# A change to a kernel

A Trainium2 kernel in raw Bass. Each change is traced through the code before it is run; then its result is given, and at the end why.

## The inputs

From the reference program:

~~~python
kernel_name = 'mk_decoder_preln_d2_seqx_r4_5f9f77'
~~~

The reference program's inputs, by name, type and shape:

~~~text
x: float32 [8, 112, 512]
ctx_2048: float32 [8, 375, 512]
mask_BxS2_ik0: int32 [8, 375]
mask_BxS2_bk0: bool [8, 375]
L0_attn_wq: float32 [512, 512]
L0_attn_bq: float32 [512]
L0_attn_wk: float32 [512, 512]
L0_attn_bk: float32 [512]
L0_attn_wv: float32 [512, 512]
L0_attn_bv: float32 [512]
L0_attn_wo: float32 [512, 512]
L0_attn_bo: float32 [512]
L0_xattn_Wq: float32 [512, 512]
L0_xattn_bq: float32 [512]
L0_xattn_Wk: float32 [512, 512]
L0_xattn_bk: float32 [512]
L0_xattn_Wv: float32 [512, 512]
L0_xattn_bv: float32 [512]
L0_xattn_Wo: float32 [512, 512]
L0_xattn_bo: float32 [512]
L0_xattn_ln_gamma: float32 [512]
L0_xattn_ln_beta: float32 [512]
L0_xattn_residual_scale: float32 []
L0_ffn_ln1_w: float32 [512]
L0_ffn_ln2_w: float32 [512]
L0_ffn_Wq: float32 [512, 4096]
L0_ffn_Wk: float32 [512, 512]
L0_ffn_Wv: float32 [512, 512]
L0_ffn_Wo: float32 [4096, 512]
L0_ffn_Wr: float32 [512, 32]
L0_ffn_expert_bias: float32 [32]
L0_ffn_Wg: float32 [32, 512, 256]
L0_ffn_Wu: float32 [32, 512, 256]
L0_ffn_Wd: float32 [32, 256, 512]
L0_ffn_Wsg: float32 [512, 256]
L0_ffn_Wsu: float32 [512, 256]
L0_ffn_Wsd: float32 [256, 512]
L1_attn_Wq: float32 [512, 512]
L1_attn_Wk: float32 [512, 512]
L1_attn_Wv: float32 [512, 512]
L1_attn_Wo: float32 [512, 512]
L1_attn_learnable_bias: float32 [32, 256]
L1_attn_softmax_offset: float32 [32]
L1_xattn_norm_w: float32 [512]
L1_xattn_wq: float32 [512, 512]
L1_xattn_wk: float32 [512, 512]
L1_xattn_wv: float32 [512, 512]
L1_xattn_wo: float32 [512, 512]
L1_xattn_wg: float32 [512, 512]
L1_ffn_w_gate: float32 [2048, 512]
L1_ffn_w_up: float32 [2048, 512]
L1_ffn_w_down: float32 [512, 2048]
~~~

## The kernel

This version passes the check below. Parts that the changes do not touch are left out, as marked.

~~~python
from collections import namedtuple
from contextlib import ExitStack, contextmanager
import numpy as np
import concourse.bass as bass
from concourse import mybir
F32 = mybir.dt.float32
F32R = mybir.dt.float32r
BF16 = mybir.dt.bfloat16
I32 = mybir.dt.int32
U8 = mybir.dt.uint8
ALU = mybir.AluOpType
ACT = mybir.ActivationFunctionType
AX_X = mybir.AxisListType.X
P = 128
B, S, D = 8, 112, 512
KC = D // P
T = B * S
NH = 2
HB = B // NH
HT = T // NH
# ... lines 21 to 26 left out
E_MOE, TOPK, EI = 32, 8, 256
NC = EI // P
NP_ = 3
HP = P // 2
# ... lines 31 to 34 left out
NR = 4
# ... lines 36 to 43 left out
HR = D + E_MOE
EW = 2 * KC * EI + NC * D
FFN = 2048
NG = 4
GQ = 8
# ... lines 49 to 70 left out
NROW = _at
# ... lines 72 to 81 left out
class Early:
# ... lines 83 to 91 left out
    def split_high(self, act, loaded, hi_done):
        act.wait_ge(loaded, 16 * len(self.raws))
        for raw, hi in zip(self.raws, self.his):
            act.activation(hi, raw, ACT.Copy).then_inc(hi_done, 1)
# ... lines 96 to 102 left out
class Norm:
    def __init__(self, nc, g, name, src, kind, eps2=0.0, w=None, keep=None, rows=None, ready=0, loads=(),
                 arrived=None):
        self.loads, self.arrived = loads, arrived
# ... lines 107 to 113 stand in the diff
        self.ahead, self.first = (), None
        (self.stats_done, self.aggr_done, self.var_done, self.rstd_done, self.h_done, self.ssq_done, self.ms_done,
         self.rrms_done, self.y_done, self.tr_done, self.hi_done, self.lo_done, self.early_in, self.early_hi,
         self.early_lo) = map(sem, ("stats", "aggr", "var", "rstd", "h", "ssq", "ms", "rrms", "y", "tr", "hi", "lo",
                                    "early_in", "early_hi", "early_lo"))
    def begin(self, ctx, early, ahead=(), first=None):
        ctx.enter_context(self.stack)
        self.early, self.ahead, self.first = early, ahead, first
# ... lines 122 to 127 left out
    def moments(self, dve, b):
        dve.wait_ge(self.stats_done, b + 1)
        dve.bn_aggr(self.mv[:, b, :], self.g.stats[:, b, :]).then_inc(self.aggr_done, 1)
        dve.wait_ge(self.aggr_done, b + 1)
        dve.tensor_scalar(self.var[:, b:b + 1], self.mv[:, b, 1:2], 1e-5, None, ALU.add).then_inc(self.var_done, 1)
    def roots(self, pool, b):
        power, one = self.g.const("power")[0:S, 0:1], slice(b, b + 1)
        rstd, ssq, ms, rrms = (t[:, one] for t in (self.rstd, self.ssq, self.ms, self.rrms))
        pool.wait_ge(self.var_done, b + 1)
        pool.tensor_tensor(rstd, self.var[:, one], power, ALU.pow).then_inc(self.rstd_done, 1)
        if self.kind == "ln_rms":
            pool.wait_ge(self.rstd_done, b + 1)
            pool.tensor_tensor(ssq, rstd, rstd, ALU.mult).then_inc(self.ssq_done, 1)
            pool.wait_ge(self.ssq_done, 2 * b + 1)
            pool.tensor_tensor(ssq, ssq, self.mv[:, b, 1:2], ALU.mult).then_inc(self.ssq_done, 1)
            pool.wait_ge(self.ssq_done, 2 * b + 2)
            pool.tensor_scalar(ms, ssq, self.eps2, None, ALU.add).then_inc(self.ms_done, 1)
            pool.wait_ge(self.ms_done, b + 1)
            pool.tensor_tensor(rrms, ms, power, ALU.pow).then_inc(self.rrms_done, 1)
    def rows(self, dve, b):
        dve.wait_ge(self.rstd_done, b + 1)
        dve.tensor_scalar(self.h[:, b, :], self.src[:, b, :], self.mv[:, b, 0:1], self.rstd[:, b:b + 1],
                          ALU.subtract, ALU.mult).then_inc(self.h_done, 1)
        if self.kind == "ln_rms":
            dve.wait_ge(self.rrms_done, b + 1)
            dve.wait_ge(self.h_done, b + 1)
            dve.scalar_tensor_tensor(self.y[:, b, :], self.h[:, b, :], self.rrms[:, b:b + 1], self.w,
                                     ALU.mult, ALU.mult).then_inc(self.y_done, 1)
# ... lines 156 to 201 left out
    def gpsimd(self, pool):
# ... lines 203 to 209 left out
        pool.tensor_tensor(self.rstd[:, :], self.var[:, :], self.g.const("power")[0:S, :], ALU.pow).then_inc(self.rstd_done, 1)
        self.early.split_low(pool, self.early_hi, self.early_lo)
    def scalar(self, act):
        g = self.g
        def transposed_high(b):
            act.wait_ge(self.tr_done, b + 1)
            act.activation(g.hT_hi[:, :, b * S:(b + 1) * S], g.bank[b][:, 0:KC * S].rearrange("p (k s) -> p k s", k=KC),
                           ACT.Copy).then_inc(self.hi_done, 1)
        if self.arrived:
            pieces = len(self.early.raws)
            act.wait_ge(self.arrived, 16 * pieces)
            for b in range(B):
                if b < pieces:
                    act.activation(self.early.his[b], self.early.raws[b], ACT.Copy).then_inc(self.early_hi, 1)
# ... lines 224 to 227 left out
        self.early.split_high(act, self.early_in, self.early_hi)
        for b in range(2, B):
            transposed_high(b)
    def transposes(self, pe, at, to):
        g, ready = self.g, self.h_done if self.kind == "ln" else self.y_done
        if self.first and at == 0:
            pe.wait_ge(self.first.consts_in, 16)
        for b in range(at, to):
            pe.wait_ge(ready, b + 1)
            for k in range(KC):
                t = pe.transpose(g.bank[b][:, k * S:(k + 1) * S], self.y[:, b, k * P:(k + 1) * P],
                                 g.const("ident")[0:S, 0:S])
            t.then_inc(self.tr_done, 1)
def mm3(pe, out, w_hi, w_lo, x_hi, x_lo, first, last):
    pe.matmul(out, w_hi, x_hi, start=first, stop=False)
# ... lines 243 to 249 stand in the diff
        sem = ctx.enter_context(semaphores(nc, name))
        raw, w_hi, w_lo = weights
        if also:
# ... lines 253 to 255 left out
        if early:
            early_in, early_hi, early_lo = map(sem, ("early_in", "early_hi", "early_lo"))
        raw_in = [sem("raw_in0"), sem("raw_in1")]
        hi_done, lo_done, mm_done, out_done = map(sem, ("hi", "lo", "mm", "out"))
# ... lines 260 to 287 left out
        def _(sp):
# ... lines 289 to 296 left out
            if spill:
                sp.dma_start(spill[1], spill[0]).then_inc(spill[2], 16)
# ... lines 299 to 315 left out
        def _(act):
            def split_high(i, u):
                act.wait_ge(raw_in[u], 16 * i)
                act.activation(w_hi[:, u, :], raw[:, u, :], ACT.Copy).then_inc(hi_done, 1)
            def also_part(i):
                return also_raw[:, bass.ds(i * AW, AW)] if also_arrived else also_raw[:, :]
            def body(i, last):
                if value and last:
                    act.wait_ge(v_in, 16)
                    act.activation(v_hi[:, :, :], v_raw[:, :, :], ACT.Copy).then_inc(v_hi_done, 1)
                for u in range(2):
# ... lines 327 to 329 left out
                    for t in range(NH if rope and not near else 0):
                        r = 2 * u + t
                        act.wait_ge(mm_done, done_by(i, r))
                        act.wait_ge(out_done, 4 * i + r + 1)
                        act.activation(turned[0:64, r, :], g.bank[r][64:P, 0:HT], ACT.Copy).then_inc(swap_done, 1)
                        act.activation(turned[64:P, r, :], g.bank[r][0:64, 0:HT], ACT.Copy).then_inc(swap_done, 1)
                if also:
# ... lines 337 to 340 left out
                    act.activation(also_all_hi[:, bass.ds(i * AW, AW)], also_part(i), ACT.Copy).then_inc(also_hi, 1)
# ... lines 342 to 344 left out
            if early and not early.reuses:
                early.split_high(act, early.arrived or early_in, early_hi)
            if early and early.reuses:
                act.wait_ge(mm_done, 2 * M)
                early.split_high(act, early_in, early_hi)
            if parts:
                act.wait_ge(spill[2], 16)
# ... lines 352 to 357 stand in the diff
                    act.activation(v_out[:, b, :], g.bank[4 + b % 4][0:S, :], ACT.Sigmoid).then_inc(v_done, 1)
        @block.gpsimd
        def _(pool):
            norm.gpsimd(pool)
            pool.sem_inc(lo_done, 2)
            if value and hd == 16:
# ... lines 364 to 368 left out
            def body(i, last):
                if value and last:
# ... lines 371 to 391 left out
        def _(dve):
            norm.vector(dve)
            dve.sem_inc(out_done, 4)
            if needs:
                dve.wait_ge(needs, 16)
            def body(i, last):
                for u in range(2):
                    for t in range(NH):
# ... lines 400 to 409 left out
                        elif bias is not None:
                            dve.tensor_scalar(dst, g.bank[r][:, 0:HT], bias[:, 2 * i + u:2 * i + u + 1] if isinstance(i, int) else
                                              bias[:, bass.ds(2 * i + u, 1)], scale or 1.0,
                                              ALU.add, ALU.mult).then_inc(out_done, 1)
                        else:
                            dve.tensor_scalar(dst, g.bank[r][:, 0:HT], scale or 1.0, None,
                                              ALU.mult).then_inc(out_done, 1)
                    if rope:
                        for t in range(NH):
# ... lines 419 to 421 left out
                            dve.tensor_tensor(out[:, 2 * i + u, t * HT:(t + 1) * HT], cosd[:, r, :], turned[:, r, :],
                                              ALU.add).then_inc(out_done, 1)
# ... lines 424 to 428 left out
            if value:
                for b in range(B if heads is not None else 0):
                    dve.wait_ge(v_mm, b + 1)
                    src = g.bank[4 + b % 4][0:S, :]
                    if parts:
                        dve.wait_ge(part_done, b + 1)
                        dve.tensor_tensor(parts[1](b), src, parts[0](b).bitcast(F32), ALU.subtract).then_inc(v_done, 1)
# ... lines 436 to 445 left out
        def _(pe):
# ... lines 447 to 454 left out
            for t in range(NH):
                pe.wait_ge(norm.lo_done, HB * (t + 1))
                for u in range(2):
                    pe.wait_ge(norm.early_lo, u + 1)
                    unit(0, u, t)
                    if t == 0 and u == 0:
                        norm.transposes(pe, norm.front, B)
            with pe.Fori(1, M // 2) as i:
                for u in range(2):
                    pe.wait_ge(lo_done, 2 * i + u + 1)
                    for t in range(NH):
                        pe.wait_ge(out_done, 4 * i + 2 * u + t + 1)
                        unit(i, u, t)
            if value:
                pe.wait_ge(v_lo_done, 1)
                for b in range(B):
                    if b >= 4:
                        pe.wait_ge(v_done, b - 3)
                    for k in range(KC):
                        x = mm3(pe, g.bank[4 + b % 4][0:S, :], g.hT_hi[:, k, b * S:(b + 1) * S],
# ... lines 475 to 481 stand in the diff
    NK = S + 1 if sink is not None else S
    with ExitStack() as ctx:
        def sb(n, shape, dt=F32):
            return ctx.enter_context(nc.sbuf_tensor(f"{name}_{n}", shape, dt))
# ... lines 486 to 490 left out
        pT = sb("pT", [NK, 4, 4, S])
        r_few = sb("r_few", [P, S])
# ... lines 493 to 499 stand in the diff
        ps_s, ps_t, ps_o, ps_y = g.bank[0:4], g.bank[4:6], g.bank[6], g.bank[7]
        (wo_in, q_done, s_done, sr_done, top_done, sub_done, exp_done, t_done, pT_done, pv_done, few_done, rT_mm,
         r_done, oT_done, y_done, add_done, bo_done, sink_set) = map(sem, (
# ... lines 503 to 505 left out
        assert nc.sbuf_base <= (GATE_AT if sink is not None else ROWS_AT) - PAIR
        block = ctx.enter_context(nc.Block())
        def head_rows(j):
            return slice(HD * j, HD * (j + 1))
        def rounds(n):
            if SG == 1:
# ... lines 512 to 519 left out
        def _(pool):
# ... lines 521 to 527 left out
            if sink is not None:
                pool.tensor_copy(s_rows[:, :, :, :, S], sink.rearrange("p (g j h) -> p g j h", g=2, j=4)).then_inc(sink_set, 1)
            for n in range(N):
                if n >= SG + 2 and (n - 2) % SG == 0:
                    following.roots(pool, (n - 2) // SG - 1)
                for j in range(4):
                    if sink is not None and n == 0 and j == 0:
# ... lines 535 to 538 left out
            for b in range((N - 3) // SG, B - 1):
                following.roots(pool, b)
        @block.scalar
        def _(act):
            def take_q(b):
# ... lines 544 to 550 stand in the diff
                act.activation(p_rows[:, n % 2, j], p_rows[:, n % 2, j], ACT.Exp).then_inc(exp_done, 1)
            def turned(n, j):
                act.wait_ge(t_done, 4 * n + j + 1)
                if n:
                    act.wait_ge(pv_done, n)
                act.activation(pT[:, j], ps_t[j % 2][0:NK, 0:4 * S].rearrange("p (h s) -> p h s", h=4), ACT.Copy
                               ).then_inc(pT_done, 1)
            def inverses(b):
                act.wait_ge(rT_mm, b + 1)
                if b:
                    act.wait_ge(oT_done, b)
# ... lines 562 to 568 stand in the diff
            for n in range(N):
                for j in range(4):
                    turned(n, j)
                if n + 1 < N:
                    for j in range(4):
# ... lines 574 to 581 stand in the diff
                dve.wait_ge(s_done, n + 1)
                if n >= 2:
                    dve.wait_ge(sub_done, 4 * (n - 2) + j + 1)
                dve.scalar_tensor_tensor(s_rows[:, n % 2, j, :, 0:S],
                                         ps_s[j][0:S, 0:4 * S].rearrange("p (h s) -> p h s", h=4), scale,
                                         bias(n % SG, j), ALU.mult, ALU.add).then_inc(sr_done, 1)
                dve.wait_ge(sr_done, 4 * n + j + 1)
                dve.tensor_reduce(top[:, n % 2, j, :], s_rows[:, n % 2, j], AX_X, ALU.max).then_inc(top_done, 1)
            def few_inverses(b):
                dve.wait_ge(pv_done, SG * (b + 1))
                if b:
                    dve.wait_ge(rT_mm, b)
                dve.reciprocal(r_few[:, :], ps_y[:, 0:S]).then_inc(few_done, 1)
            def heads_out(b):
                dve.wait_ge(pv_done, SG * (b + 1))
                dve.wait_ge(r_done, b + 1)
# ... lines 598 to 601 left out
            def add(b):
# ... lines 603 to 605 left out
                dve.tensor_tensor(x[:, b, :], ps_y[0:S, :], x[:, b, :], ALU.add).then_inc(add_done, 1)
# ... lines 607 to 611 left out
            if bias_in:
                dve.wait_ge(bias_in, 16)
# ... lines 614 to 618 left out
            for n in range(N):
# ... lines 620 to 628 left out
                if ends:
                    if b:
                        following.rows(dve, b - 1)
# ... lines 632 to 634 left out
        def _(pe):
            def scores(n):
                b = n // SG
# ... lines 638 to 648 stand in the diff
                pe.wait_ge(exp_done, 4 * n + j + 1)
                if 4 * n + j >= 2:
                    pe.wait_ge(pT_done, 4 * n + j - 1)
                for r in range(4):
                    t = pe.transpose(ps_t[j % 2][0:NK, r * S:(r + 1) * S], p_rows[:, n % 2, j, r, :],
                                     g.const("ident")[0:S, 0:S])
                t.then_inc(t_done, 1)
            def values(n):
                b = n // SG
                pe.wait_ge(pT_done, 4 * n + 4)
                if n % SG == 0 and b:
                    pe.wait_ge(oT_done, b)
                for r, (c, i) in enumerate(rounds(n)):
                    for j in range(4):
                        at = HD * ((4 * c + j) * SG + i)
# ... lines 664 to 700 left out
def cross_attention(nc, g, name, x, qT, ctx_dram, context, w_hi, w_lo, wo_dram, kind, k_bias=None, v_bias=None,
# ... lines 702 to 704 left out
    clip = kind == "clip"
    with ExitStack() as ctx:
        def sb(n, shape, dt=F32):
            return ctx.enter_context(nc.sbuf_tensor(f"{name}_{n}", shape, dt))
# ... lines 709 to 715 left out
        r_T = sb("r_T", [P, KC, S])
# ... lines 717 to 721 left out
        if clip:
            s_clip = sb("s_clip", [CW, 4, CK, S])
            p_sum = sb("p_sum", [CW, 2, 4, S])
            part_sum, p_sum_done, ones_done = map(sem, ("part_sum", "p_sum", "ones"))
# ... lines 726 to 730 left out
            clip_done, beta_done, st_done, mv_done, var_done, rstd_done, sc_done = map(
                sem, ("clip", "beta", "st", "mv", "var", "rstd", "sc"))
# ... lines 733 to 741 left out
        ps_s, ps_kv, ps_o, ps_y = g.bank[0:4], g.bank[4:6], g.bank[6], g.bank[7]
        assert nc.sbuf_base <= (ROWS_AT if clip else GATE_AT - 4 * EW)
        block = ctx.enter_context(nc.Block())
        def by_head(ap):
            return ap.rearrange("p (c s) -> p c s", s=S)
# ... lines 747 to 755 left out
        def _(pool):
# ... lines 757 to 760 left out
            def root(b):
                pool.wait_ge(var_done, b + 1)
                pool.tensor_tensor(rstd[:, :], var[:, :], g.const("power")[0:S, 0:1], ALU.pow).then_inc(rstd_done, 1)
            def chunk_sum(b, c):
# ... lines 765 to 767 left out
                if n >= 2:
                    pool.wait_ge(ones_done, n - 1)
# ... lines 770 to 775 left out
            for b in range(B):
                if clip:
# ... lines 778 to 785 left out
                    pool.tensor_tensor(x[:, b, :], x[:, b, :], norm.beta, ALU.add).then_inc(beta_done, 1)
                    if b:
                        following.roots(pool, b - 1)
# ... lines 789 to 798 stand in the diff
                pool.tensor_copy(r_wide[:, :, :], r_den[:, :].unsqueeze(2).broadcast_to([S, H, HD])
                                 ).then_inc(wide_done, 1)
        @block.scalar
        def _(act):
            def split_high(b):
# ... lines 804 to 806 left out
                act.activation(c_hi[b % 2][:, :, :], c_raw[:, :, :], ACT.Copy).then_inc(c_hi_done, 1)
            def exponent(b, h):
                n = H * b + h
                if clip:
# ... lines 811 to 826 left out
        def _(dve):
# ... lines 828 to 857 left out
            def turned(b, h):
# ... lines 859 to 862 left out
                dve.tensor_copy(pT[:, h // 4 % 2, h % 4], by_head(ps_s[h % 4][0:CW, 0:CK * S])).then_inc(pT_done, 1)
            def inverse(b):
                dve.wait_ge(exp_done, H * (b + 1))
                if b:
                    dve.wait_ge(wide_done, b)
                dve.reciprocal(r_den[:, :], den[:, b % 2, :]).then_inc(rd_done, 1)
# ... lines 869 to 881 stand in the diff
                dve.tensor_tensor(oT[:, :, :], by_head(ps_o[:, 0:KC * S]), r_T[:, :, :], ALU.mult).then_inc(oT_done, 1)
            def rows_of(b):
                dve.wait_ge(y_done, b + 1)
                if clip:
                    dve.scalar_tensor_tensor(y_rows[:, :], ps_y[0:S, :], norm.rs, norm.bo_rs,
                                             ALU.mult, ALU.add).then_inc(rows_done, 1)
                else:
                    dve.tensor_tensor(y_rows[:, :], ps_y[0:S, :], gate[:, b, :], ALU.mult).then_inc(rows_done, 1)
            def add(b):
                dve.wait_ge(rows_done, b + 1)
                if clip:
# ... lines 893 to 901 left out
            def finish(b):
                if clip:
                    dve.wait_ge(sc_done, b + 1)
                    dve.wait_ge(rstd_done, b + 1)
                    dve.wait_ge(beta_done, b + 1)
                    dve.scalar_tensor_tensor(x[:, b, :], scaled[:, :], rstd[:, 0:1], x[:, b, :], ALU.mult, ALU.add
# ... lines 908 to 915 stand in the diff
                for j in range(4):
                    clip_scores(b, j)
                keys_values(b + 1, 0)
                keys_values(b + 1, 1)
                if b:
                    rows_of(b - 1)
# ... lines 922 to 939 stand in the diff
                    inverse(b - 1)
                for h in range(4):
# ... lines 942 to 951 left out
                    top(b, h)
                if b:
# ... lines 954 to 961 stand in the diff
                turned(b, 6)
                turned(b, 7)
                keys_values(b + 1, 2)
# ... lines 965 to 970 stand in the diff
                    keys_values(b + 1, 2 * c)
            for m in range(UN):
                keys_values(0, m)
            for b in range(B):
                if clip:
                    clip_batch(b)
                else:
                    max_batch(b)
# ... lines 979 to 985 stand in the diff
        @block.tensor
        def _(pe):
# ... lines 988 to 1008 left out
            def head_rows(j):
                return slice(HD * j, HD * (j + 1))
# ... lines 1011 to 1040 left out
            def values(b, c):
# ... lines 1042 to 1045 left out
                if clip:
# ... lines 1047 to 1050 left out
                for kc in range(CK):
                    for j in range(4):
                        o = pe.matmul(ps_o[head_rows(j), at], v[:, b % 2, kc, HD * (4 * c + j):HD * (4 * c + j + 1)],
                                      pT[:, c % 2, j, kc, :], start=(kc == 0), stop=(kc == CK - 1))
                o.then_inc(pv_done, 1)
# ... lines 1056 to 1063 stand in the diff
                d.then_inc(ones_done, 1)
            def spread(b):
                pe.wait_ge(wide_done, b + 1)
                if b:
                    pe.wait_ge(rows_done, b)
                for c in range(KC):
                    r = pe.matmul(ps_y[:, c * S:(c + 1) * S], r_wide[:, 4 * c:4 * c + 4, :], g.const("ident")[0:S, 0:S],
                                  start=True, stop=True)
                r.then_inc(rT_mm, 1)
            def out_rows(b):
                pe.wait_ge(oT_done, b + 1)
                for k in range(KC):
                    y = pe.matmul(ps_y[0:S, :], oT[:, k, :], wo[:, k, :], start=(k == 0), stop=(k == KC - 1))
# ... lines 1077 to 1130 left out
def group_attention(nc, g, name, x2, q, kT, v_parts, weights, wq_dram, wo_dram, rope, causal, refill):
# ... lines 1132 to 1136 left out
    scale = float(P) ** -0.5
    with ExitStack() as ctx:
        def sb(n, shape, dt=F32):
            return ctx.enter_context(nc.sbuf_tensor(f"{name}_{n}", shape, dt))
# ... lines 1141 to 1154 left out
        ps_st, ps_q, ps_o, ps_y = g.bank[0:2], g.bank[2:4], g.bank[4:6], g.bank[6:8]
        raw_in = [sem("raw_in0"), sem("raw_in1")]
        (wh_done, wl_done, qm_done, swap_done, sin_done, cos_done, q_done) = map(sem, (
# ... lines 1158 to 1197 left out
        def _(pool):
# ... lines 1199 to 1214 left out
            def probabilities(n, u):
                pool.wait_ge(r_done, 2 * n + u + 1)
# ... lines 1217 to 1239 left out
        def _(act):
            def split_high(i):
# ... lines 1242 to 1245 left out
                act.activation(w_hi[:, i % 2, :], raw[:, i % 2, :], ACT.Copy).then_inc(wh_done, 1)
            def swap(i):
# ... lines 1248 to 1250 left out
                if i >= 2:
                    act.wait_ge(q_done, i - 1)
                act.activation(turned[0:64, i % 2, :], ps_q[i % 2][64:P, 0:HT], ACT.Copy).then_inc(swap_done, 1)
                act.activation(turned[64:P, i % 2, :], ps_q[i % 2][0:64, 0:HT], ACT.Copy).then_inc(swap_done, 1)
            def output_weights(grp):
                for p in range(4):
# ... lines 1257 to 1261 left out
                    act.activation(wo_hi[:, piece(p)], wo_raw[:, piece(p)], ACT.Copy).then_inc(woh_done, 1)
# ... lines 1263 to 1265 left out
            def turned_rows(n, u):
# ... lines 1267 to 1269 left out
                act.activation(pT_hi[:, u], heads(ps_st[u][0:S]), ACT.Copy).then_inc(ph_done, 1)
            def heads_high(n, u):
# ... lines 1272 to 1274 left out
                act.activation(oT_hi[:, u], heads(ps_o[u]), ACT.Copy).then_inc(oh_done, 1)
# ... lines 1276 to 1297 left out
        def _(dve):
            def cosine(i):
# ... lines 1300 to 1303 left out
                if grp:
                    dve.wait_ge(s_done, 2 * (B * (grp - 1) + HB * (t + 1)))
                dve.tensor_tensor(tokens(q[:, m, t * HT:(t + 1) * HT]), tokens(ps_q[i % 2][:, 0:HT]), table(rope[0]),
                                  ALU.mult).then_inc(cos_done, 1)
            def put_q(i):
# ... lines 1309 to 1311 left out
                now = q[:, m, t * HT:(t + 1) * HT]
                dve.wait_ge(sin_done, i + 1)
                dve.wait_ge(cos_done, i + 1)
                dve.tensor_tensor(now, now, turned[:, i % 2, :], ALU.add).then_inc(q_done, 1)
# ... lines 1316 to 1332 left out
            def denominator(n, u):
# ... lines 1334 to 1336 left out
                dve.reciprocal(r_den[:, u, :], den[:, u, :]).then_inc(r_done, 1)
            def add(n):
# ... lines 1339 to 1342 left out
                dve.tensor_tensor(x2[:, b, :], ps_y[n % 2][0:S, :], x2[:, b, :], ALU.add).then_inc(add_done, 1)
# ... lines 1344 to 1381 left out
        def _(pe):
            def query(i):
# ... lines 1384 to 1389 left out
                for k in range(KC):
                    at = slice(k * P, (k + 1) * P)
                    now = slice(t * HT, (t + 1) * HT)
# ... lines 1393 to 1395 left out
            def scores(n):
                grp, b = divmod(n, B)
                now = slice(b * S, (b + 1) * S)
                pe.wait_ge(q_done, UG * grp + (GQ if b < HB else UG))
# ... lines 1400 to 1451 left out
def moe(nc, g, name, x, x_back, x2, w, wr_dram, bias, consts_dram, w_dram, rows_dram, sums_dram):
    with ExitStack() as ctx:
        def sb(n, shape, dt=F32):
            return ctx.enter_context(nc.sbuf_tensor(f"{name}_{n}", shape, dt))
# ... lines 1456 to 1481 left out
        before = sb("before", [S, S], BF16)
# ... lines 1483 to 1490 left out
        row = sb("row", [S, B, TOPK])
# ... lines 1492 to 1513 left out
        rows = [sb(f"slot_rows{i}", [P, HR]) for i in range(NR - 1)]
# ... lines 1515 to 1532 left out
        halves = (slice(0, HP), slice(HP, P))
# ... lines 1534 to 1637 left out
        def _(act):
# ... lines 1639 to 1664 left out
            def weigh_blocks(b):
                act.wait_ge(ob_done, b + 1)
                act.activation(one_blk[:, b % 4], one_blk[:, b % 4].bitcast(F32), ACT.Copy,
                               scale=mconst("token")[0:S, b:b + 1]).then_inc(or_done, 1)
# ... lines 1669 to 1777 left out
                dve.tensor_scalar(over[:, :], mconst("halves")[0:E_MOE], nb[:, 0:1], None, ALU.is_lt).then_inc(nb_step, 1)
# ... lines 1779 to 1846 left out
            dve.tensor_copy(before[:, :], mconst("before")[0:S]).then_inc(c16_done, 1)
# ... lines 1848 to 1936 left out
        def _(pe):
# ... lines 1938 to 2015 left out
            for b in range(B):
                if b % HB == 0:
                    pe.wait_ge(scT_done, b // HB + 1)
# ... lines 2019 to 2095 left out
def experts(nc, g, norm, name, w_dram, E, acc, weights, shares_dram=None):
    U = NH * NC
    DT = NH * KC
    with ExitStack() as ctx:
        def sb(n, shape, dt=F32):
            return ctx.enter_context(nc.sbuf_tensor(f"{name}_{n}", shape, dt))
# ... lines 2102 to 2162 left out
        def _(act):
            def split_high(e, slot, i):
                if i == 0:
                    act.wait_ge(raw_in, 16 * e)
                act.activation(w_hi[:, slot, i * PW:(i + 1) * PW], raw[:, i * PW:(i + 1) * PW], ACT.Copy).then_inc(hi_done, 1)
            def body(e, slot, first, last):
                for n in range(U):
# ... lines 2170 to 2176 left out
                    act.activation(a_hi[:, t, c, :], prod[:, c, :], ACT.Copy).then_inc(ah_done, 1)
# ... lines 2178 to 2215 left out
        def _(pe):
# ... lines 2217 to 2236 left out
            def body(e, slot, first, last):
                if first:
                    pe.wait_ge(norm.early_lo, 2)
                    pe.wait_ge(norm.lo_done, HB)
# ... lines 2241 to 2257 left out
def add_back(nc, g, name, x, acc, out=None):
    with semaphores(nc, name) as sem, nc.Block() as block:
# ... lines 2260 to 2276 left out
        if out is not None:
            @block.sync
            def _(sp):
                for i in range(2):
                    sp.wait_ge(x_done, HB * (i + 1))
# ... lines 2282 to 2285 left out
def transposed(nc, g, name):
    with nc.sbuf_tensor(f"{name}_hT_hi", [P, KC, T], F32R) as hi, nc.sbuf_tensor(f"{name}_hT_lo", [P, KC, T], F32R) as lo:
# ... lines 2288 to 2295 left out
def program(nc, a, out):
    with ExitStack() as ctx:
        def sb(n, shape, dt=F32):
            return ctx.enter_context(nc.sbuf_tensor(n, shape, dt))
        g = Shared()
        g.bank = [ctx.enter_context(nc.psum_tensor(f"bank{i}", [P, 512], F32)) for i in range(8)]
        consts = sb("consts", [P, NCONST])
        rows = sb("late_rows", [P, NROW - NROW0])
# ... lines 2304 to 2306 left out
        g.const = lambda n: consts[:, CONSTS[n][0]:CONSTS[n][0] + CONSTS[n][1]]
        def row(n):
            at, width = ROWS[n]
            return rows0[:, at:at + width] if at < NROW0 else rows[:, at - NROW0:at - NROW0 + width]
        g.row = row
# ... lines 2312 to 2324 left out
        ready = nc.alloc_semaphore("ready")
        x_spilled = nc.dram_tensor("x_spilled", (S, B, D), F32).ap()
        x_out, x_back = nc.alloc_semaphore("x_out"), nc.alloc_semaphore("x_back")
        x_kv_in, x_ctx_in, y_kv_in, y_ctx_in, b_bias_in, y_mask_in = (
            nc.alloc_semaphore(n) for n in ("x_kv_in", "x_ctx_in", "y_kv_in", "y_ctx_in", "b_bias_in", "y_mask_in"))
# ... lines 2330 to 2334 left out
        pvec_in, consts_in = nc.alloc_semaphore("pvec_in"), nc.alloc_semaphore("consts_in")
# ... lines 2336 to 2343 left out
        def small_parts(dve):
            dve.memset(g.ones[:, :], 1.0).then_inc(ready, 1)
            dve.wait_ge(loaded, 16 * 4)
            dve.tensor_scalar(x_high[:, :], x_mask[:, :], 0.5, 100.0, ALU.is_gt, ALU.mult).then_inc(ready, 1)
            dve.tensor_copy(y_valid[:, :], y_mask[:, :]).then_inc(ready, 1)
            dve.tensor_scalar(rs[:, :], g.row("res_scale"), 0.0, 0.3, ALU.max, ALU.min).then_inc(ready, 1)
            dve.wait_ge(ready, 4)
            dve.tensor_scalar(bo_rs[:, :], g.row("x_bo"), rs[:, 0:1], None, ALU.mult).then_inc(ready, 1)
            dve.tensor_scalar(x_high[:, :], x_high[:, :], 50.0, None, ALU.subtract).then_inc(ready, 1)
        def weight_pair(st, name, raw=None):
# ... lines 2354 to 2360 left out
        def expert_weights(st, name, raw):
            return (raw,
                    st.enter_context(nc.sbuf_tensor(f"{name}_w_hi", [P, 2, EW], F32R)),
                    st.enter_context(nc.sbuf_tensor(f"{name}_w_lo", [P, 2, EW], F32R)))
# ... lines 2365 to 2369 left out
        with ExitStack() as st:
            qk = st.enter_context(nc.sbuf_tensor("a_qk", [P, 2 * KC, T], F32))
            v = st.enter_context(nc.sbuf_tensor("a_v", [S, B, D], F32))
            with transposed(nc, g, "a"), ExitStack() as w:
                weights = weight_pair(w, "a")
                norm = Norm(nc, g, "a_norm", x, "ln", rows=norm_rows).begin(w, first_pair(a["a_wqk"], weights), small_loads, first)
                project(nc, g, norm, "a_proj", a["a_wqk"], 2 * KC, qk, weights, bias=pvec[:, 0:8],
                        value=(a["a_wv"], v, 16, 32, g.row("a_bv")[0:S]), meanwhile=small_parts, needs=pvec_in)
# ... lines 2378 to 2383 left out
        with ExitStack() as st:
            q = st.enter_context(nc.sbuf_tensor("x_q", [P, KC, T], F32))
            kv_hi = st.enter_context(nc.sbuf_tensor("x_kv_hi", [P, 2, KC, D], F32R))
            kv_lo = st.enter_context(nc.sbuf_tensor("x_kv_lo", [P, 2, KC, D], F32R))
            context = context_parts(st, "x")
            with transposed(nc, g, "x"), ExitStack() as w:
                weights = weight_pair(w, "x", x_raw)
                kv_raw = w.enter_context(nc.sbuf_tensor("x_kv_raw", [P, 2 * KC * D], F32))
                x_norm.begin(w, first_pair(a["x_wq"], weights), [(kv_raw[:, :], a["x_wkv"], x_kv_in),
                                                                 (context[0][:, :, :], a["ctxT"][0], x_ctx_in)])
                project(nc, g, x_norm, "x_proj", a["x_wq"], KC, q, weights, bias=pvec[:, 8:12], scale=32 ** -0.5,
                        also=(a["x_wkv"], kv_raw, flat(kv_hi), flat(kv_lo), x_kv_in),
                        early=Early([a["ctxT"][0]], *([c[:, :, :]] for c in context), arrived=x_ctx_in))
# ... lines 2397 to 2402 left out
        with ExitStack() as st:
# ... lines 2404 to 2410 left out
            with transposed(nc, g, "f"):
                with ExitStack() as w:
                    f_norm.begin(w, first_pair(a["f_wk"], weights))
                    project(nc, g, f_norm, "f_k", a["f_wk"], NG, kT, weights, rope=rope, value=(a["f_wv"], None, NG, P, None),
                            early=first_pair(a["f_wq"][0], weights, reuses=True), parts=v_parts,
                            spill=(x[:, :, :], x_spilled, x_out))
                with nc.sbuf_tensor("f_q", [P, GQ, T], F32) as q:
                    group_attention(nc, g, "f_att", x2, q, kT, v_parts, weights, a["f_wq"], a["f_wo"], rope,
                                    causal, refill=(x[:, :, :], x_spilled, x_back))
        moe(nc, g, "m", x, x_back, x2, g.row("ln2_w")[0:S], a["m_wr"], g.row("expert_bias")[0:S], a["m_consts"],
            a["m_w"], m_rows, m_sums)
        to_mixture.close()
        y_bias = ctx.enter_context(nc.sbuf_tensor("y_bias", [P, B * S2], BF16))
        norm_w = ctx.enter_context(nc.sbuf_tensor("norm_w", [P, D], F32))
        with ExitStack() as st:
# ... lines 2426 to 2431 stand in the diff
                def mask_to_bias(dve):
                    dve.wait_ge(y_mask_in, 32)
                    dve.tensor_scalar(y_bias[:, :], y_mask_row[:, :], 1.0, -NEG, ALU.subtract, ALU.mult)
                h = w.enter_context(nc.sbuf_tensor("b_norm_h", [S, B, D], F32))
                norm = Norm(nc, g, "b_norm", x, "ln", rows=h).begin(
                    w, first_pair(a["b_wqk"], weights),
                          ahead=[(bias[:, :, :], a["b_bias"], b_bias_in),
# ... lines 2439 to 2452 stand in the diff
            kv_lo = st.enter_context(nc.sbuf_tensor("y_kv_lo", [P, 2, KC, D], F32R))
            context = context_parts(st, "y")
            with transposed(nc, g, "y"), ExitStack() as w:
                weights = weight_pair(w, "y", y_raw)
                kv_raw = w.enter_context(nc.sbuf_tensor("y_kv_raw", [P, 2 * KC * D], F32))
                y_norm.begin(w, first_pair(a["y_wq"], weights), [(kv_raw[:, :], a["y_wkv"], y_kv_in),
                                                                 (context[0][:, :, :], a["ctxT"][0], y_ctx_in)])
                project(nc, g, y_norm, "y_proj", a["y_wq"], KC, q, weights, scale=32 ** -0.5,
                        value=(a["y_wg"], gate, None, None, None), also=(a["y_wkv"], kv_raw, flat(kv_hi), flat(kv_lo), y_kv_in),
                        early=Early([a["ctxT"][0]], *([c[:, :, :]] for c in context), arrived=y_ctx_in))
            z_raw = nc.alloc_sbuf_tensor_at("z_raw", [P, EW], F32, offset=GATE_AT - 4 * EW)
            z_norm = Norm(nc, g, "z_norm", x, "ln", rows=norm_rows, ready=B - 1, arrived=z_raw_in,
                          loads=[(z_raw[:, i * PW:(i + 1) * PW], a["z_w"][0, :, i * PW:(i + 1) * PW]) for i in range(NP_)])
            cross_attention(nc, g, "y_att", x, q, a["ctxT"], context, kv_hi, kv_lo, a["y_wo"], "max", mask_cols=y_valid,
                            mask_row=y_bias, gate=gate, following=z_norm)
# ... lines 2468 to 2524 left out
    put_m("halves", np.tile(np.arange(T // HP)[None, :] * HP, (P, 1)).astype(np.float32))
# ... lines 2526 to 2581 left out
~~~

## The check

Each version is built for the chip and then run in the instruction-level simulator with its race detector on. The run must end, and the outputs must be finite and agree with the reference within bounds. A version can fail by a data race, a semaphore race, a deadlock, NaN or inf, wrong values, a read of memory that it has not written, or a refusal by the build. The simulator fills memory that was never written with NaN and refuses most reads of bytes that still belong to an earlier tile.

## Change 1, to the kernel above

~~~diff
--- before.py
+++ after.py
@@ -107,7 +107,7 @@
         self.stack = ExitStack()
         sem = self.stack.enter_context(semaphores(nc, name))
         self.g, self.src, self.kind, self.eps2, self.w, self.ready = g, src, kind, eps2, w, ready
-        self.front = ready or HB
+        self.front = ready or B
         self.y = rows
         self.h = keep if kind == "ln_rms" else rows
         self.mv, self.var, self.rstd, self.ssq, self.ms, self.rrms = g.norm
@@ -243,7 +243,8 @@
     pe.matmul(out, w_hi, x_lo, start=False, stop=False)
     return pe.matmul(out, w_lo, x_hi, start=False, stop=last)
 def project(nc, g, norm, name, w_dram, M, out, weights, bias=None, scale=None, rope=None, value=None, also=None,
-            early=None, meanwhile=None, parts=None, spill=None, needs=None):
+            early=None, meanwhile=None, parts=None, spill=None, needs=None,
+            halve=None):
     with ExitStack() as ctx:
         def sb(n, shape, dt=F32):
             return ctx.enter_context(nc.sbuf_tensor(f"{name}_{n}", shape, dt))
@@ -352,6 +353,11 @@
                 for b in range(B):
                     act.wait_ge(v_mm, b + 1)
                     act.activation(parts[0](b), g.bank[4 + b % 4][0:S, :], ACT.Copy).then_inc(part_done, 1)
+            if halve:
+                q_half, scales = halve
+                act.wait_ge(out_done, 4 + KC * NH)
+                for h in range(2):
+                    act.activation(q_half[:, h], out[:, 0:KC, 0:S], ACT.Copy, scale=scales[:, h:h + 1])
             if value and heads is None:
                 for b in range(B):
                     act.wait_ge(v_mm, b + 1)
@@ -475,7 +481,7 @@
                                 g.hT_lo[:, k, b * S:(b + 1) * S], v_hi[:, k, :], v_lo[:, k, :], k == 0, k == KC - 1)
                     x.then_inc(v_mm, 1)
 def self_attention(nc, g, name, x, qT, kT, v, heads, scale, bias, wo_dram, tables_dram, wo_bias=None, sink=None, bias_in=None,
-                   halves=None, following=None):
+                   halves=None, q_even=None, following=None):
     SG = heads // 16
     N = B * SG
     HD = 32
@@ -493,7 +499,7 @@
         r_T = sb("r_T", [P, KC, S])
         oT = sb("oT", [P, KC, S])
         if SG == 2:
-            q_half = sb("q_half", [P, 2, 2, KC, S])
+            q_half = (q_even, sb("q_odd", [P, 2, KC, S]))
         tables = sb("tables", [P, 4 * SG * HD + KC * P])
         one_of = tables[:, 0:4 * SG * HD].rearrange("p (h e) -> p h e", e=HD)
         spread_to = tables[:, 4 * SG * HD:].rearrange("p (c m) -> p c m", c=KC)
@@ -544,7 +550,7 @@
                 if b >= 2:
                     act.wait_ge(s_done, SG * (b - 1))
                 for i in range(2):
-                    act.activation(q_half[:, b % 2, i], qT[:, :, b * S:(b + 1) * S], ACT.Copy,
+                    act.activation(q_half[b % 2][:, i], qT[:, :, b * S:(b + 1) * S], ACT.Copy,
                                    scale=halves[:, i:i + 1]).then_inc(q_done, 1)
             def exponent(n, j):
                 act.wait_ge(sub_done, 4 * n + j + 1)
@@ -562,7 +568,6 @@
                 act.activation(r_T[:, :, :], ps_y[:, 0:KC * S].rearrange("p (c s) -> p c s", c=KC), ACT.Copy
                                ).then_inc(r_done, 1)
             if SG == 2:
-                take_q(0)
                 take_q(1)
             for j in range(4):
                 exponent(0, j)
@@ -574,8 +579,8 @@
                         exponent(n + 1, j)
                 if n % SG == SG - 1:
                     inverses(n // SG)
-                if SG == 2 and n % 2 and n // 2 + 2 < B:
-                    take_q(n // 2 + 2)
+                if SG == 2 and n % 2 == 0 and 2 <= n // 2 + 1 < B:
+                    take_q(n // 2 + 1)
         @block.vector
         def _(dve):
             def scale_bias_max(n, j):
@@ -638,11 +643,11 @@
                 now = slice(b * S, (b + 1) * S)
                 if n:
                     pe.wait_ge(sr_done, 4 * n)
-                if SG == 2:
-                    pe.wait_ge(q_done, 2 * b + 2)
+                if SG == 2 and b:
+                    pe.wait_ge(q_done, 2 * b)
                 for r, (c, i) in enumerate(rounds(n)):
                     for j in range(4):
-                        q = qT[head_rows(j), c, now] if SG == 1 else q_half[head_rows(j), b % 2, i, c, :]
+                        q = qT[head_rows(j), c, now] if SG == 1 else q_half[b % 2][head_rows(j), i, c, :]
                         s = pe.matmul(ps_s[j][0:S, r * S:(r + 1) * S], q, kT[head_rows(j), c, now], start=True, stop=True)
                 s.then_inc(s_done, 1)
             def turn(n, j):
@@ -789,10 +794,10 @@
                     if b == B - 1:
                         root(b)
                     continue
+                if b:
+                    following.roots(pool, b - 1)
                 if b + 2 < B:
                     split_low(b + 2)
-                if b:
-                    following.roots(pool, b - 1)
                 pool.wait_ge(rd_done, b + 1)
                 if b:
                     pool.wait_ge(rT_mm, b)
@@ -869,13 +874,17 @@
             def spread(b):
                 dve.wait_ge(rT_mm, b + 1)
                 dve.tensor_copy(r_T[:, :, :], by_head(ps_y[:, 0:KC * S])).then_inc(r_done, 1)
+            def inverse_sums(b, c):
+                dve.wait_ge(ones_done, 4 * b + c // 2 * 2 + 2)
+                dve.reciprocal(r_T[:, c, :], ps_y[:, c * S:(c + 1) * S]).then_inc(r_done, 1)
             def heads_out(b):
                 if clip:
-                    dve.wait_ge(ones_done, 4 * b + 4)
-                    dve.reciprocal(r_T[:, :, :], by_head(ps_y[:, 0:KC * S])).then_inc(r_done, 1)
+                    inverse_sums(b, 2)
+                    inverse_sums(b, 3)
+                    dve.wait_ge(r_done, KC * b + KC)
                 else:
                     spread(b)
-                dve.wait_ge(r_done, b + 1)
+                    dve.wait_ge(r_done, b + 1)
                 dve.wait_ge(pv_done, 4 * b + 4)
                 if b:
                     dve.wait_ge(y_done, b)
@@ -908,8 +917,6 @@
                                              ).then_inc(add_done, 1)
                 dve.wait_ge(add_done, b + 1)
                 following.row_stats(dve, b)
-                if b < following.ready:
-                    following.moments(dve, b)
             def clip_batch(b):
                 if b:
                     heads_out(b - 1)
@@ -922,18 +929,22 @@
                     add(b - 1)
                 for j in range(4, 8):
                     clip_scores(b, j)
-                if b >= 2:
-                    following.rows(dve, b - 2)
                 if b:
                     finish(b - 1)
                 keys_values(b + 1, 2)
                 for j in range(8, 12):
                     clip_scores(b, j)
+                if b:
+                    following.moments(dve, b - 1)
                 keys_values(b + 1, 3)
                 keys_values(b + 1, 4)
                 for j in range(12, 16):
                     clip_scores(b, j)
+                inverse_sums(b, 0)
+                inverse_sums(b, 1)
                 keys_values(b + 1, 5)
+                if b >= 2:
+                    following.rows(dve, b - 2)
                 keys_values(b + 1, 6)
             def max_batch(b):
                 if b:
@@ -954,8 +965,6 @@
                     rows_of(b - 1)
                 turned(b, 4)
                 turned(b, 5)
-                if b >= 2:
-                    following.rows(dve, b - 2)
                 if b:
                     add(b - 1)
                     finish(b - 1)
@@ -965,6 +974,11 @@
                 for c in range(2, KC):
                     for j in range(4):
                         top(b, 4 * c + j)
+                    if b:
+                        if c == 2:
+                            following.moments(dve, b - 1)
+                        else:
+                            following.rows(dve, b - 1)
                     keys_values(b + 1, 2 * c - 1)
                     for j in range(4):
                         turned(b, 4 * c + j)
@@ -979,7 +993,8 @@
             if not clip:
                 inverse(B - 1)
             heads_out(B - 1)
-            following.rows(dve, B - 2)
+            if clip:
+                following.rows(dve, B - 2)
             rows_of(B - 1)
             add(B - 1)
             finish(B - 1)
@@ -1056,8 +1071,10 @@
             def sums(b, c):
                 pe.wait_ge(p_sum_done, KC * b + c + 1)
                 if c == 0 and b:
-                    pe.wait_ge(r_done, b)
+                    pe.wait_ge(r_done, KC * b)
                     pe.wait_ge(rows_done, b)
+                if c == 2:
+                    pe.wait_ge(r_done, KC * b + 2)
                 for j in range(4):
                     d = pe.matmul(ps_y[head_rows(j), c * S:(c + 1) * S], g.ones[0:CW, 0:HD], p_sum[:, c % 2, j, :],
                                   start=True, stop=True)
@@ -2426,6 +2443,7 @@
             qk = st.enter_context(nc.sbuf_tensor("b_qk", [P, 2 * KC, T], F32))
             v = st.enter_context(nc.sbuf_tensor("b_v", [S, B, 2 * D], F32))
             bias = st.enter_context(nc.sbuf_tensor("b_bias", [S, 32, S], F32))
+            q_even = st.enter_context(nc.sbuf_tensor("b_q_even", [P, 2, KC, S], F32))
             with transposed(nc, g, "b"), ExitStack() as w:
                 weights = weight_pair(w, "b")
                 y_mask_row = w.enter_context(nc.sbuf_tensor("y_mask_row", [P, B * S2], U8))
@@ -2439,14 +2457,14 @@
                                  (y_mask_row[:, :], a["y_mask_row"].partition_broadcast(P), y_mask_in),
                                  (norm_w[:, :], a["norm_w"].partition_broadcast(P), y_mask_in)])
                 project(nc, g, norm, "b_proj", a["b_wqk"], 2 * KC, qk, weights, rope=(g.const("cos16"), g.const("sin16"), 8),
-                        value=(a["b_wv"], v, 32, 16, None), meanwhile=mask_to_bias)
+                        value=(a["b_wv"], v, 32, 16, None), meanwhile=mask_to_bias, halve=(q_even, g.const("halves")))
             gate = nc.alloc_sbuf_tensor_at("y_gate", [S, B, D], F32, offset=GATE_AT)
             y_raw = nc.alloc_sbuf_tensor_at("y_raw", [P, 2, KC * P], F32, offset=GATE_AT - PAIR)
             y_norm = Norm(nc, g, "y_norm", x, "ln_rms", eps2=1e-6, w=norm_w[0:S], keep=gate, rows=norm_rows, ready=B - 1,
                           arrived=y_raw_in, loads=[(y_raw[:, u, :], a["y_wq"][u]) for u in range(2)])
             self_attention(nc, g, "b_att", x, qk[:, 0:KC], qk[:, KC:2 * KC], v, 32, 16 ** -0.5,
                            lambda sg, j: bias[:, 16 * sg + 4 * j:16 * sg + 4 * j + 4, :], a["b_wo"],
-                           a["spread8"], sink=g.row("offset")[0:S], bias_in=b_bias_in, halves=g.const("halves"), following=y_norm)
+                           a["spread8"], sink=g.row("offset")[0:S], bias_in=b_bias_in, halves=g.const("halves"), q_even=q_even, following=y_norm)
         with ExitStack() as st:
             q = st.enter_context(nc.sbuf_tensor("y_q", [P, KC, T], F32))
             kv_hi = st.enter_context(nc.sbuf_tensor("y_kv_hi", [P, 2, KC, D], F32R))
~~~

### Trace

1. Diff in order.
- `Norm.front` becomes `ready or B`: transposes into banks 0..7.
- `project` gains `halve`: ACT waits `out_done` 12 and writes `q_even`, with no increment.
- `self_attention`: `q_half` becomes a pair, `take_q(0)` is dropped, later `take_q` calls move, and the `q_done` waits fall by 2.
- `cross_attention` Pool, max kind: `following.roots` goes ahead of `split_low`.
- DVE: `r_T` is inverted by column chunk c, so `r_done` rises 4 per batch in clip. `moments` and `rows` move.
- PE: `sums` waits on the new `r_done` counts.
- `program`: allocates `q_even` and passes it.

2. Front. For norms with `ready=0`, front goes 4 to 8. Could PE overwrite a bank still being read? Transposes 0..7 each use their own `g.bank[b]` and wait `h_done` b+1. After them, `unit(0, 0, 0)` needs `lo_done` 4, as before. The inner call becomes `transposes(pe, 8, 8)`, an empty loop whose `t.then_inc` is inside the body. Norms with `ready=7` keep 7. If the omitted `vector` interleaves on `front`, the printed lines do not show it. The transposes depend on DVE rows and not on units, so no cycle appears.

3. `halve` count. DVE starts with `sem_inc(out_done, 4)` and adds one per (i, u, t). PE's own wait `4 * i + 2 * u + t + 1` agrees with four per i. After i=0 and i=1 the value is 4+8=12, which covers m = 2i+u = 0..3, that is `out[:, 0:KC]`. The wait `4 + KC * NH` is 12. The increments come from one engine in order, so 12 has one meaning. The q writes do not depend on later ACT work, so this wait cannot hang.

4. `halve` operands. `q_half[:, h]` is [P, 4, 112], and so is `out[:, 0:KC, 0:S]`. The scale column comes from `g.const("halves")`, the same operand `take_q` uses. Who orders the PE read of `q_even` in the next block? No increment is attached, but the project block ends before `self_attention` opens its own. `mask_to_bias` likewise hands `y_bias` over a block end with no increment. It closes on the block boundary.

5. Space. `q_half` was 2*2*4*112*4 = 7168 bytes. Now 3584 are in `q_odd` and 3584 in `q_even`, so the attention total and its assert are unchanged. During `b_proj` there are 3584 bytes more. The total needs constants and sizes in lines left out and cannot be formed; some risk stays.

6. `take_q` counts. `take_q(1)` brings `q_done` to 2, `take_q(2)` to 4, `take_q(7)` to 14. PE waits 2b: 2 for b=1, 4 for b=2, 14 for b=7, and batch 0 reads `q_even`. The loop condition gives n=2 for b=2, n=6 for b=4, n=12 for b=7; n=0 gives 1 and n=14 gives 8, both excluded. Every batch is taken once. Overwriting slot b%2 waits `s_done` 2(b-1): for b=2 that is 2, so scores 0 and 1 have read `q_even`. For b=3 it is 4, covering batch 1.

7. Can moving `take_q(2)` from the end of n=1 to the end of n=2 hang? ACT reaches it after `turned(2, j)` and `exponent(3, j)`, which need PE's `turn(2)`, `values(1)` and `scores(3)`. PE needs it at `scores(4)`. If PE keeps scores one round ahead, `scores(4)` belongs to round 3, after all of these. Scores two rounds ahead, placed before `turn(n)`, would cycle; PE's main loop is left out.

8. Clip inverses. PE `sums(b, c)` brings `ones_done` to 4b+c+1. `inverse_sums(b, 0)` and `(b, 1)` wait 4b+2, while c=2 and c=3 wait 4b+4. Could DVE read bank 7 while PE writes chunk 2? PE at c=2 waits `r_done` 4b+2, reached only after both reciprocals complete. At c=0 it waits 4b, the whole previous batch. For b=0: ones 2, r 2, ones 4, r 4. For b=7: ones 30, r 30, ones 32, r 32. No bank collision.

9. Is `r_T` overwritten early? `inverse_sums(b, 0)` follows `heads_out(b-1)`, whose product raises `oT_done`. PE's output rows follow that, and DVE has waited `y_done` b in `rows_of(b-1)` by then. The reader is finished. `heads_out` waits `r_done` 4b+4 before reading all of `r_T`, so the read-after-write on one engine is guarded.

10. Hang in clip? DVE waits `ones_done` 4b+2 after clipping scores 12..15. Chunks 0 and 1 need exponents 0..7 and Pool sums, all upstream. PE can issue kv units 5 and 6 without evacuation of 5, since two banks were freed by 3 and 4. `sums(b, 2)` needs DVE past scores 12..15, so PE must issue those first. PE's loop is omitted, but the sum of chunk 2 comes late through ACT and Pool; nothing printed contradicts the needed order.

11. Clip norm trips. `moments(b-1)` covers 0..6 as b<7 did; `rows(b-2)` covers 0..5 and the tail does 6. Pool's `roots(b-1)` ends its clip iteration b; DVE asks for `rows(b-2)`, satisfied by Pool's iteration b-1. `moments` reads `stats[:, b]`, per batch, behind `stats_done`. No slot is reused.

12. Max norm trips. `moments(b-1)` runs at c=2 and `rows(b-1)` at c=3 for b=1..7, giving 0..6; the tail is restricted to clip. At c=3 DVE waits `rstd_done` b. Pool gets there after iteration b-1's `rd_done` b, given by `inverse(b-1)` earlier in the same `max_batch(b)`, and `rT_mm` b-1. Then `roots(b-1)` needs `var_done` b, given at c=2. Had `split_low(b+2)` stayed in front, Pool might have waited on context work; now it does not.

13. Does delaying `split_low(b+2)` starve anything? In batch b DVE evacuates kv of b+1, whose low part was made in Pool's iteration b-1 after `roots(b-2)`, needing only batch b-1's c=2. The low part of b+2 is needed from batch b+1. No cycle.

14. Weighing. Counts, slots and banks agree in every printed place. The riskiest new access is the reciprocal of bank 7 between sums 1 and 2, closed by `pe.wait_ge(r_done, KC * b + 2)`. The leftover doubts are the omitted PE orders (a hang) and the space in `b_proj`. The forecast is a pass.

Verdict before the run: it passes the check (chance of passing: 82 in 100).

### Result

The version passed the check. It also gave the right result on a Trainium2 chip.

## Why change 1 passed

A near version failed with a data race:

~~~text
PsumBankConflict: PSUM bank conflict (core 0): DVE READ(bank7) and the earlier PE WRITE(bank7) both use PSUM bank 7, partitions 0-31, and nothing orders them: the earlier instruction is PE instruction #1263 and engine DVE is only synchronized with PE instructions through #1250.
Prior Instruction I-4120 :  PE Matmult wait:S[x_att_p_sum]>=2 out=[dt.float32@bank7_set+112:[[512, 32], [1, 112]]] in=[dt.float32@x_att_p_sum_set+448:[[896, 125], [1, 112]], dt.float32@ones_set:[[32, 125], [1, 32]]] start_tensor_calc=True stop_tensor_calc=True tile_size=(128, 32) tile_position=(0, 0) 
[cut]
~~~

From that version to this one:

~~~diff
--- before.py
+++ after.py
@@ -876,5 +876,5 @@
                 dve.tensor_copy(r_T[:, :, :], by_head(ps_y[:, 0:KC * S])).then_inc(r_done, 1)
             def inverse_sums(b, c):
-                dve.wait_ge(ones_done, 4 * b + c + 1)
+                dve.wait_ge(ones_done, 4 * b + c // 2 * 2 + 2)
                 dve.reciprocal(r_T[:, c, :], ps_y[:, c * S:(c + 1) * S]).then_inc(r_done, 1)
             def heads_out(b):
@@ -1074,4 +1074,6 @@
                     pe.wait_ge(r_done, KC * b)
                     pe.wait_ge(rows_done, b)
+                if c == 2:
+                    pe.wait_ge(r_done, KC * b + 2)
                 for j in range(4):
                     d = pe.matmul(ps_y[head_rows(j), c * S:(c + 1) * S], g.ones[0:CW, 0:HD], p_sum[:, c % 2, j, :],
~~~

The easiest place to break is PSUM bank 7 in the clip attention. PE writes four column chunks of sums there while DVE now inverts them chunk by chunk. The rule comes from the message, and the Trainium skill's PSUM page agrees: two engines may not use one bank and quadrant at once, even at disjoint columns.

Two lines alternate the engines in pairs. `dve.wait_ge(ones_done, 4 * b + c // 2 * 2 + 2)` holds the reciprocals of chunks 0 and 1 until both sums have landed, and those of 2 and 3 until all four have. `pe.wait_ge(r_done, KC * b + 2)` at c == 2 holds PE until the first two reciprocals are complete. For batch 0 the sequence is ones 2, r 2, ones 4, r 4.

The near version waited `4 * b + c + 1` and had no PE wait at c == 2. In its message PE #1263 writes bank 7 at column 112, chunk 1, after `x_att_p_sum` >= 2, so b = 0. DVE was synchronized only through #1250. The DVE reader is not named; likely it is the reciprocal of chunk 0 after `ones_done` 1. That chunk 2 would collide without the PE wait alone was not run separately.

The trace in hindsight. The forecast was right, and step 8 decided it: 2, 2, 4, 4 for batch 0 and 30, 30, 32, 32 for batch 7 recount correctly. It asked about chunk 2. The near run collided on chunk 1, which the 4b+2 wait in the same step covers.

Step 11 is false in "ends its clip iteration b": `root(b)` follows directly when b is 7; the order it needs survives. Its "as b<7 did" takes the `ready` of the clip kind's following norm as 7, and no printed line gives that value.

Step 2 (DVE order), step 3 (one `out_done` per unit), step 7 (scores one round ahead), and step 10 (PE order) rest on left-out lines. Step 4 leans on a block end whose ordering no printed line states. Step 5 left the total open. The simulator pass settles the build space, these waits and the race check for this program; the chip run gave the right result.

To carry over. When one bank-wide PSUM read is split by columns so that it overlaps the matmuls filling the bank, check both directions by bank and quadrant: the reader's wait must cover every matmul already free to run there, and the next matmul must wait for those reads.
